# A change to a kernel

A Trainium2 kernel in raw Bass. Each change is traced through the code before it is run; then its result is given, and at the end why.

## The inputs

From the reference program:

~~~python
kernel_name = 'mk_flamingo_gated_d1_seqx_r4_1e13eb'
~~~

The reference program's inputs, by name, type and shape:

~~~text
x: float32 [2, 1024, 256]
ctx_1024: float32 [2, 77, 256]
g_xattn: float32 [1]
g_ffn: float32 [1]
L0_xattn_Wq: float32 [256, 512]
L0_xattn_Wk: float32 [256, 512]
L0_xattn_Wv: float32 [256, 512]
L0_xattn_Wo: float32 [512, 256]
L0_xattn_bo: float32 [256]
L0_ffn_w1: float32 [1024, 256]
L0_ffn_b1: float32 [1024]
L0_ffn_w2: float32 [256, 1024]
L0_ffn_b2: float32 [256]
~~~

## The kernel

This version passes the check below. Parts that the changes do not touch are left out, as marked.

~~~python
from contextlib import ExitStack
import concourse.bass as bass
from concourse import mybir
ALU = mybir.AluOpType
ACT = mybir.ActivationFunctionType
AX = mybir.AxisListType
F32 = mybir.dt.float32
BF16 = mybir.dt.bfloat16
F32R = mybir.dt.float32r
I8 = mybir.dt.int8
P = 128
B, N, D = 2, 1024, 256
M = 77
H, HD = 8, 64
INNER = H * HD
F = 1024
DK = D // P
PAIRS = H // 2
HALF = H // 2 * M
HM = H * M
MP = 2 * M
MW = 80
VW = 2 * MW
HMP = H * MW
MC = HMP // P
FC = F // P
TB = N // P
TILES = B * TB
TP = TILES // 2
SCALE = float(HD) ** -0.5
EPS = 1e-5
AQ, WQ = 16.0, 64.0
EARLY = 4
WARM = (5, 2)
assert M < MW and HMP % P == 0 and VW % 32 == 0
U_PIECES = ((0, 0, 128, 0, 0),
            (1, 0, 32, 0, 128), (1, 32, 32, 1, 0), (1, 64, 64, 1, 32),
            (2, 0, 64, 1, 96), (2, 64, 64, 2, 0),
            (3, 0, 64, 2, 64), (3, 64, 32, 2, 128), (3, 96, 32, 3, 0),
            (4, 0, 128, 3, 32))
PARTS = ((0, 0), (0, 1), (1, 0))
def flamingo_kernel(nc, x, ctx_in, g_xattn, g_ffn, wq, wk, wv, wo, bo, w1, b1, w2, b2, out):
    x_v = x.rearrange("b (p t) d -> p b t d", p=P)
    out_v = out.rearrange("b (p t) d -> p b t d", p=P)
    with ExitStack() as stack:
        def sb(name, shape, dt=F32):
            return stack.enter_context(nc.sbuf_tensor(name, shape, dt))
        def ps(name, shape):
            return stack.enter_context(nc.psum_tensor(name, shape, F32))
        def sem(name):
            return stack.enter_context(nc.semaphore(name))
# ... lines 52 to 57 left out
        w1_sb = sb("w1_sb", [P, FC, D])
# ... lines 59 to 65 left out
        bo_at = sb("bo_at", [P, P])
        first_row = sb("first_row", [P, P], BF16)
        warm = sb("warm", [P, 512], BF16)
        mhalf = sb("mhalf", [P, 2])
        ctxT = sb("ctxT", [P, DK, MP])
        wqT = sb("wqT", [P, PAIRS, D])
        kz = sb("kz", [P, B, PAIRS, MP])
# ... lines 73 to 75 left out
        w1q = sb("w1q", [P, FC, D], I8)
# ... lines 77 to 86 left out
        ve1 = sb("ve1", [P, TILES])
        nm1 = sb("nm1", [P, TILES])
        rstd1 = sb("rstd1", [P, TILES])
        nb1 = sb("nb1", [P, TILES])
# ... lines 91 to 94 left out
        den = sb("den", [P, 2, H])
        rden = sb("rden", [P, 2, H])
        pT = sb("pT", [P, 2, 2, HMP], F32R)
        pT_full = sb("pT_full", [P, HMP])
        st2 = sb("st2", [P, 2, 6])
        mv2 = sb("mv2", [P, 2, 2])
        ve2 = sb("ve2", [P, 2, 1])
# ... lines 102 to 108 left out
        tr_ps = ps("tr_ps", [P, 1024])
        h_ps = ps("h_ps", [P, 2, 512])
        of_ps = ps("of_ps", [P, 2, 512])
        pT_ps = tr_ps[:, 0:HMP]
# ... lines 113 to 115 left out
        ffn_ps = of_ps[:, 1, 0:D]
# ... lines 117 to 122 left out
        def yT_of(T):
            return yT_last[T] if T in yT_last else yT_ps
        def ffn_of(T):
            return ffn_last[T] if T in ffn_last else ffn_ps
        def head_blocks(z, j, q):
            at = q * (z.shape[3] // 2)
            return z[HD * q:HD * q + HD, :, 2 * j:2 * j + 2, at:at + M].rearrange("p b c m -> p c b m")
        def probs_v(T):
            return probs[:, T % 2, :].rearrange("p (h m) -> p h m", m=MW)[:, :, 0:M]
        def pair_bank(j, q):
            return tr_ps[HD * q:HD * q + HD, 512 * j:512 * j + 2 * MP].rearrange("p (c b m) -> p c b m", c=2, b=B)
        a_banks = {(0, 0): sc_ps[:, :, 0:HALF], (0, 1): of_ps[:, :, 0:HALF],
                   (1, 0): h_ps[:, :, 0:HALF], (1, 1): h_ps[:, :, 0:HALF]}
        def a_of(b, c, part):
            return a_sb[:, part, b, c, :].rearrange("p (a m) -> p a m", a=2)
        def u_of(b, n, part):
            return u_sb[:, part, MC * b + 2 * n:MC * b + min(2 * n + 2, MC), :].rearrange("p c n -> p (c n)")
        u_banks = {(0, 0): h_ps[:, 0, :], (0, 1): h_ps[:, 1, :], (0, 2): ffn_ps,
                   (1, 0): h_ps[:, 0, :], (1, 1): h_ps[:, 1, :], (1, 2): h_ps[:, 0, 0:D]}
        x_in = [sem(f"x_in{j}") for j in range(4)]
        ctx_in_sb = sem("ctx_in_sb")
        wk_in, wq_in, wv_in, wo_in, w1_in, w2_in = (sem(n) for n in ("wk_in", "wq_in", "wv_in", "wo_in", "w1_in", "w2_in"))
        g_in, bo_in, b1_in, b2_in = sem("g_in"), sem("bo_in"), sem("b1_in"), sem("b2_in")
        warm_set, zeroed, ident_set, consts, kz_zero, vz_zero, pad_set = (sem(n) for n in (
            "warm_set", "zeroed", "ident_set", "consts", "kz_zero", "vz_zero", "pad_set"))
# ... lines 148 to 151 left out
        v_psum, v01_ready, v23_ready = sem("v_psum"), sem("v01_ready"), sem("v23_ready")
        u_psum, u_high, u_ready = sem("u_psum"), sem("u_high"), sem("u_ready")
        tg_ready = sem("tg_ready")
        w1_rounded, w2_rounded, wT_psum, w1T_ready, w2T_ready = (sem(n) for n in (
            "w1_rounded", "w2_rounded", "wT_psum", "w1T_ready", "w2T_ready"))
        b1_step, b1_ready, b2_step, b2_ready = sem("b1_step"), sem("b1_ready"), sem("b2_step"), sem("b2_ready")
        st1_done, mv1_ready, ve1_ready, pow1_done, rstd1_ready = (sem(n) for n in (
            "st1_done", "mv1_ready", "ve1_ready", "pow1_done", "rstd1_ready"))
        xn_ready, xT_psum, xT_high, xT_ready = sem("xn_ready"), sem("xT_psum"), sem("xT_high"), sem("xT_ready")
        scores_ready, max_ready, centered, exp_done = sem("scores_ready"), sem("max_ready"), sem("centered"), sem("exp_done")
        den_ready, rden_ready, probs_ready = sem("den_ready"), sem("rden_ready"), sem("probs_ready")
        pT_psum, pT_high, pT_free, pT_low = sem("pT_psum"), sem("pT_high"), sem("pT_free"), sem("pT_low")
        attn_psum, x1_ready = sem("attn_psum"), sem("x1_ready")
        st2_done, mv2_ready, ve2_ready, rstd2_ready, nb2_ready = (sem(n) for n in (
            "st2_done", "mv2_ready", "ve2_ready", "rstd2_ready", "nb2_ready"))
# ... lines 167 to 169 left out
        block = stack.enter_context(nc.Block())
        def live(T):
            return 0 <= T < TILES
        @block.sync
        def _(sp):
            sp.dma_start(ctx_sb[:, :, :], ctx_in.rearrange("b m d -> m b d")).then_inc(ctx_in_sb, 16)
            sp.dma_start(wk_sb[:, :, :], wk.rearrange("(c p) n -> p c n", p=P)).then_inc(wk_in, 16)
            sp.dma_start(wq_sb[:, :, :], wq.rearrange("(c p) n -> p c n", p=P)).then_inc(wq_in, 16)
            sp.dma_start(x_sb[:, 0:2, :], x_v[:, 0, 0:2, :]).then_inc(x_in[0], 16)
            sp.dma_start(wv_sb[:, :, :], wv.rearrange("(c p) n -> p c n", p=P)).then_inc(wv_in, 16)
            sp.dma_start(x_sb[:, 2:4, :], x_v[:, 0, 2:4, :]).then_inc(x_in[1], 16)
            sp.dma_start(wo_sb[:, :, :], wo.rearrange("(c p) n -> p c n", p=P)).then_inc(wo_in, 16)
            sp.dma_start(g_sb[:, 0:1], g_xattn.rearrange("(a n) -> a n", a=1).to_broadcast([P, 1])).then_inc(g_in, 16)
            sp.dma_start(g_sb[:, 1:2], g_ffn.rearrange("(a n) -> a n", a=1).to_broadcast([P, 1])).then_inc(g_in, 16)
            sp.wait_ge(consts, 4)
            sp.dma_start(bo_pad[0:1, :], bo.rearrange("(a n) -> a n", a=1)).then_inc(bo_in, 16)
            sp.dma_start(x_sb[:, 4:8, :], x_v[:, 0, 4:8, :]).then_inc(x_in[2], 16)
            sp.dma_start(w1_sb[:, :, :].rearrange("p (q e) d -> p q e d", e=2),
                         w1.rearrange("(q p e) d -> p q e d", p=P, e=2)).then_inc(w1_in, 16)
            sp.dma_start(x_sb[:, 8:16, :], x_v[:, 1, :, :]).then_inc(x_in[3], 16)
            sp.dma_start(w2_sb[:, :, :], w2.rearrange("(c p) n -> p c n", p=P)).then_inc(w2_in, 16)
            sp.dma_start(b1_sb[:, :].rearrange("p (q e) -> p q e", e=2),
                         b1.rearrange("(q p e) -> p q e", p=P, e=2)).then_inc(b1_in, 16)
            sp.dma_start(b2_sb[:, :], b2.rearrange("(a n) -> a n", a=1)).then_inc(b2_in, 16)
            for p in range(TP - 1):
                b, t = 2 * p // TB, 2 * p % TB
                sp.wait_ge(result_ready, 2 * p + 2)
                sp.dma_start(out_v[:, b, t:t + 2, :], x_sb[:, 2 * p:2 * p + 2, :]).then_inc(stored, 16)
            for T in range(TILES - 2, TILES):
                sp.wait_ge(result_ready, T + 1)
                sp.dma_start(out_v[:, T // TB, T % TB, :], x_sb[:, T, :]).then_inc(stored, 16)
            sp.wait_ge(stored, 16 * (TP + 1))
        @block.gpsimd
        def _(pool):
            nc.gpsimd.memset(ident[:, :], 0.0).then_inc(zeroed, 1)
            nc.gpsimd.memset(bo_at[:, :], 0.0).then_inc(zeroed, 1)
            nc.gpsimd.memset(first_row[:, :], 0.0).then_inc(zeroed, 1)
            pool.wait_ge(zeroed, 3)
            nc.gpsimd.affine_select(out=ident[:, :], in_=ident[:, :], compare_op=ALU.not_equal, fill=1.0, base=0,
                                    pattern=[[-1, P]], channel_multiplier=1).then_inc(ident_set, 1)
            pool.wait_ge(ident_set, 1)
            nc.gpsimd.tensor_copy(ident_b[:, :], ident[:, :]).then_inc(consts, 1)
            nc.gpsimd.memset(bo_at[0:1, M:M + 1], 1.0).then_inc(consts, 1)
            nc.gpsimd.memset(first_row[0:1, :], 1.0).then_inc(consts, 1)
            nc.gpsimd.memset(bo_pad[:, :], 0.0).then_inc(consts, 1)
            nc.gpsimd.memset(mhalf[:, :], -0.5).then_inc(consts, 1)
            nc.gpsimd.memset(b2_row[:, :], 0.0).then_inc(consts, 1)
            def rstd_first(j):
                t = slice(2 * j, 2 * j + 2)
                pool.wait_ge(mv1_ready, 2 * j + 2)
                if j == 0:
                    pool.wait_ge(consts, 5)
                nc.gpsimd.tensor_scalar(ve1[:, t], mv1[:, t, 1], EPS, 1.0, ALU.add, ALU.mult).then_inc(ve1_ready, 1)
                nc.gpsimd.tensor_scalar(nm1[:, t], mv1[:, t, 0], -1.0, 1.0, ALU.mult, ALU.mult).then_inc(ve1_ready, 1)
                pool.wait_ge(ve1_ready, 2 * j + 2)
                nc.gpsimd.tensor_tensor(rstd1[:, t], ve1[:, t], mhalf[:, :], ALU.pow).then_inc(pow1_done, 1)
                pool.wait_ge(pow1_done, j + 1)
                nc.gpsimd.tensor_tensor(nb1[:, t], nm1[:, t], rstd1[:, t], ALU.mult).then_inc(rstd1_ready, 1)
            def normalise_first(T):
                pool.wait_ge(rstd1_ready, T // 2 + 1)
                if T >= 2:
                    pool.wait_ge(xT_psum, T - 1)
                nc.gpsimd.tensor_scalar(xn[:, T % 2, :], x_sb[:, T, :], rstd1[:, T:T + 1], nb1[:, T:T + 1],
                                        ALU.mult, ALU.add).then_inc(xn_ready, 1)
            def softmax_scale(T):
                pool.wait_ge(rden_ready, T + 1)
                nc.gpsimd.tensor_tensor(probs_v(T), probs_v(T), rden[:, T % 2, :].unsqueeze(2).to_broadcast([P, H, M]),
                                        ALU.mult).then_inc(probs_ready, 1)
            def probsT_low(T):
                pool.wait_ge(pT_free, T + 1)
                nc.gpsimd.tensor_tensor(pT[:, T % 2, 1, :], pT_full[:, :], pT[:, T % 2, 0, :].bitcast(F32),
                                        ALU.subtract).then_inc(pT_low, 1)
            def normalise_second(T):
                i = T % 2
                pool.wait_ge(mv2_ready, T + 1)
                nc.gpsimd.tensor_scalar(ve2[:, i, :], mv2[:, i, 1:2], EPS, 1.0 / (AQ * AQ), ALU.add, ALU.mult).then_inc(ve2_ready, 1)
                pool.wait_ge(ve2_ready, T + 1)
                nc.gpsimd.tensor_tensor(rstd2[:, i, :], ve2[:, i, :], mhalf[:, 0:1], ALU.pow).then_inc(rstd2_ready, 1)
                pool.wait_ge(rstd2_ready, T + 1)
                nc.gpsimd.tensor_scalar(nb2[:, i, :], mv2[:, i, 0:1], rstd2[:, i, 0:1], -1.0, ALU.mult, ALU.mult).then_inc(nb2_ready, 1)
                pool.wait_ge(nb2_ready, T + 1)
                if T >= 2:
                    pool.wait_ge(yT_psum, T - 1)
                nc.gpsimd.tensor_scalar(yq[:, i, :], x_sb[:, T, :], rstd2[:, i, 0:1], nb2[:, i, 0:1],
                                        ALU.mult, ALU.add).then_inc(yq_ready, 1)
            def hidden_widen(k):
                p, half = k // 2, k % 2
                for n in range(2):
                    if k == FC * 2 - 1 and n == 1:
                        pool.wait_ge(hid_last, 1)
                    else:
                        pool.wait_ge(hid_rounded, 2 * k + n + 1)
                    c = 4 * half + 2 * n
                    nc.gpsimd.tensor_copy(hid[:, p, c:c + 2, :, :].rearrange("p c i r -> p (c i r)"),
                                          hid_q[:, (2 * k + n) % 4, :]).then_inc(hid_ready, 1)
            def hidden_bias():
                pool.wait_ge(b1_in, 16)
                nc.gpsimd.tensor_scalar(b1q[:, :], b1_sb[:, :], WQ, 1.0, ALU.mult, ALU.mult).then_inc(b1_step, 1)
                pool.wait_ge(b1_step, 1)
                nc.gpsimd.tensor_scalar(b1z[:, :], b1q[:, :], AQ / WQ, 1.0, ALU.mult, ALU.mult).then_inc(b1_ready, 1)
            def output_bias():
                pool.wait_ge(b2_in, 16)
                nc.gpsimd.tensor_scalar(b2q[:, :], b2_sb[:, :], WQ, 1.0, ALU.mult, ALU.mult).then_inc(b2_step, 1)
                pool.wait_ge(b2_step, 1)
                pool.wait_ge(consts, 6)
                nc.gpsimd.tensor_scalar(b2_row[0:1, :], b2q[:, :], 1.0 / WQ, 1.0, ALU.mult, ALU.mult).then_inc(b2_ready, 1)
            rstd_first(0)
            normalise_first(0)
            normalise_first(1)
            rstd_first(1)
            normalise_first(2)
            rstd_first(2)
            softmax_scale(0)
            normalise_first(3)
            for s in range(TILES + 4):
                if live(s - 1):
                    normalise_second(s - 1)
                if s == 0:
                    rstd_first(3)
                if s == 1:
                    rstd_first(4)
                if s < EARLY:
                    probsT_low(s)
                if live(s + 1):
                    softmax_scale(s + 1)
                if s == 2:
                    hidden_bias()
                    output_bias()
                if s in (3, 4, 5):
                    rstd_first(s + 2)
                if 0 <= s - 4:
                    hidden_widen(s - 4)
                if live(s + 4):
                    normalise_first(s + 4)
        @block.scalar
        def _(act):
            def xT_copy(T):
                act.wait_ge(xT_psum, T + 1)
                nc.scalar.copy(xT[:, T % 2, 0, :, :].rearrange("p c n -> p (c n)"), xT_ps).then_inc(xT_high, 1)
            def exponentials(T):
                act.wait_ge(centered, T + 1)
                nc.scalar.activation(probs_v(T), probs_v(T), ACT.Exp, scale=SCALE).then_inc(exp_done, 1)
            def a_copy(b, c):
                act.wait_ge(a_psum, DK * b + c + 1)
                nc.scalar.copy(a_of(b, c, 0), a_banks[b, c]).then_inc(a_high, 1)
            def u_copy(b, n):
                act.wait_ge(u_psum, 3 * b + n + 1)
                nc.scalar.copy(u_of(b, n, 0), u_banks[b, n]).then_inc(u_high, 1)
            def pT_copy(T):
                act.wait_ge(pT_psum, T + 1)
                nc.scalar.copy(pT[:, T % 2, 0, :], pT_ps).then_inc(pT_high, 1)
                if T < EARLY:
                    if T > 0:
                        act.wait_ge(pT_low, T)
                    nc.scalar.copy(pT_full[:, :], pT_ps).then_inc(pT_free, 1)
            def hidden_round(k, n):
                p, half = k // 2, k % 2
                act.wait_ge(hid_psum, 2 * k + n + 1)
                if 2 * k + n >= 4:
                    act.wait_ge(hid_ready, 2 * k + n - 3)
                for c in range(2):
                    chunk = 4 * half + 2 * n + c
                    ins = nc.scalar.activation(hid_q[:, (2 * k + n) % 4, D * c:D * c + D], h_ps[:, n, D * c:D * c + D],
                                               ACT.Relu, bias=b1z[:, chunk:chunk + 1])
                ins.then_inc(hid_rounded, 1)
            def rowsT_second(T):
                act.wait_ge(yT_psum, T + 1)
                nc.scalar.copy(x2T[:, T // 2, :, T % 2, :],
                               yT_of(T).bitcast(I8).rearrange("p (r c) -> p c r", c=DK)).then_inc(x2T_ready, 1)
            def round_weights(w_in, w_sb, w_q, done):
                act.wait_ge(w_in, 16)
                src, dst = w_sb[:, :, :].rearrange("p a b -> p (a b)"), w_q[:, :, :].rearrange("p a b -> p (a b)")
                for h in range(2):
                    nc.scalar.activation(dst[:, 1024 * h:1024 * h + 1024], src[:, 1024 * h:1024 * h + 1024], ACT.Copy,
                                         scale=WQ).then_inc(done, 1)
            def w1T_copy():
                act.wait_ge(wT_psum, 1)
                src = wT_ps.bitcast(I8).rearrange("p (n c) -> p c n", c=DK)
                for c in range(DK):
                    nc.scalar.activation(w1T[:, c, :], src[:, c, :], ACT.Copy, scale=1 / WQ).then_inc(w1T_ready, 1)
            def w2T_copy():
                act.wait_ge(wT_psum, 2)
                src = wT_ps.bitcast(I8).rearrange("p (q n e) -> p e q n", q=4, e=2)
                dst = w2T[:, :, :].rearrange("p (q e) n -> p e q n", e=2)
                for e in range(2):
                    nc.scalar.activation(dst[:, e, :, :], src[:, e, :, :], ACT.Copy, scale=1 / (WQ * AQ)).then_inc(w2T_ready, 1)
            act.wait_ge(ctxT_psum, 1)
            nc.scalar.copy(ctxT[:, :, :].rearrange("p c n -> p (c n)"), sc_ps[:, 0, 0:DK * MP]).then_inc(ctxT_ready, 1)
            act.wait_ge(kz_zero, 1)
            act.wait_ge(k_psum, 1)
            for q in range(2):
                nc.scalar.copy(head_blocks(kz, 0, q), pair_bank(0, q)).then_inc(k01_ready, 1)
            for j in range(2):
                act.wait_ge(wqT_psum, j + 1)
                nc.scalar.copy(wqT[:, 2 * j:2 * j + 2, :].rearrange("p c n -> p (c n)"), h_ps[:, j, :]).then_inc(wqT_ready, 1)
            a_copy(0, 0)
            a_copy(0, 1)
            act.wait_ge(xT_psum, 2)
            nc.scalar.copy(xT[:, :, 0, :, :].rearrange("p i c n -> p i (c n)"),
                           h_ps[:, 0, :].rearrange("p (i n) -> p i n", i=2)).then_inc(xT_high, 2)
            act.wait_ge(vz_zero, 1)
            act.wait_ge(v_psum, 1)
            for q in range(2):
                nc.scalar.copy(head_blocks(vz, 0, q), pair_bank(0, q)).then_inc(v01_ready, 1)
            act.wait_ge(g_in, 32)
            nc.scalar.activation(tg[:, :], g_sb[:, :], ACT.Tanh).then_inc(tg_ready, 1)
            exponentials(0)
            for n in range(3):
                u_copy(0, n)
            xT_copy(2)
            for s in range(TILES):
                if live(s + 1):
                    exponentials(s + 1)
                pT_copy(s)
                if live(s + 3):
                    xT_copy(s + 3)
                if s == 0:
                    a_copy(1, 0)
                    round_weights(w1_in, w1_sb, w1q, w1_rounded)
                if s == 1:
                    a_copy(1, 1)
                    w1T_copy()
                if s == 2:
                    u_copy(1, 0)
                    u_copy(1, 1)
                    round_weights(w2_in, w2_sb, w2q, w2_rounded)
                if s == 3:
                    u_copy(1, 2)
                    w2T_copy()
                if s == 4:
                    act.wait_ge(b1_ready, 1)
                if s >= 4:
                    hidden_round(s - 4, 0)
                if s >= 2:
# ... lines 404 to 418 left out
        def _(dve):
            nc.vector.memset(warm[:, :], 1.0).then_inc(warm_set, 1)
            nc.vector.memset(kz[:, :, :, :], 0.0).then_inc(kz_zero, 1)
            nc.vector.memset(vz[:, :, :, :], 0.0).then_inc(vz_zero, 1)
            for i in range(2):
                pads = probs[:, i, :].rearrange("p (h m) -> p h m", m=MW)
                nc.vector.memset(pads[:, 1:H, M:MW], 0.0).then_inc(pad_set, 1)
                nc.vector.memset(pads[:, 0, M:M + 1], 1.0).then_inc(pad_set, 1)
                nc.vector.memset(pads[:, 0, M + 1:MW], 0.0).then_inc(pad_set, 1)
            def stats_first(j):
                dve.wait_ge(x_in[min(j, 2) if j < 4 else 3], 16)
                for T in (2 * j, 2 * j + 1):
                    nc.vector.bn_stats(st1[:, T, :], x_sb[:, T, :]).then_inc(st1_done, 1)
                for T in (2 * j, 2 * j + 1):
                    dve.wait_ge(st1_done, T + 1)
                    nc.vector.bn_aggr(mv1[:, T, :], st1[:, T, :]).then_inc(mv1_ready, 1)
            def center(T):
                i = T % 2
                dve.wait_ge(scores_ready, T + 1)
                nc.vector.tensor_reduce(mx[:, i, :].rearrange("p (a h) -> p a h", a=2), sc_v, AX.X,
                                        ALU.max).then_inc(max_ready, 1)
                dve.wait_ge(max_ready, T + 1)
                if T >= 2:
                    dve.wait_ge(pT_psum, T - 1)
                nc.vector.tensor_tensor(probs_v(T).rearrange("p (a h) m -> p a h m", a=2), sc_v,
                                        mx[:, i, :].rearrange("p (a h) -> p a h", a=2).unsqueeze(3)
                                        .to_broadcast([P, 2, H // 2, M]), ALU.subtract).then_inc(centered, 1)
            def denominators(T):
                i = T % 2
                dve.wait_ge(exp_done, T + 1)
                nc.vector.tensor_reduce(den[:, i, :], probs_v(T), AX.X,
                                        ALU.add).then_inc(den_ready, 1)
                dve.wait_ge(den_ready, T + 1)
                nc.vector.reciprocal(rden[:, i, :], den[:, i, :]).then_inc(rden_ready, 1)
            def a_low(b, c):
                dve.wait_ge(a_high, DK * b + c + 1)
                nc.vector.tensor_tensor(a_of(b, c, 1), a_banks[b, c], a_of(b, c, 0).bitcast(F32), ALU.subtract).then_inc(a_ready, 1)
            def u_low(b, n):
                dve.wait_ge(u_high, 3 * b + n + 1)
                nc.vector.tensor_tensor(u_of(b, n, 1), u_banks[b, n], u_of(b, n, 0).bitcast(F32), ALU.subtract).then_inc(u_ready, 1)
            def rowsT_low(T):
                i = T % 2
                dve.wait_ge(xT_high, T + 1)
                nc.vector.tensor_tensor(xT[:, i, 1, :, :].rearrange("p c n -> p (c n)"), xT_ps,
                                        xT[:, i, 0, :, :].rearrange("p c n -> p (c n)").bitcast(F32),
                                        ALU.subtract).then_inc(xT_ready, 1)
            def probsT_low(T):
                dve.wait_ge(pT_high, T + 1)
                if live(T + 3):
                    dve.wait_ge(xT_high, T + 4)
                nc.vector.tensor_tensor(pT[:, T % 2, 1, :], pT_ps, pT[:, T % 2, 0, :].bitcast(F32),
                                        ALU.subtract).then_inc(pT_low, 1)
            def residual(T):
                dve.wait_ge(attn_psum, T + 1)
                nc.vector.scalar_tensor_tensor(out=x_sb[:, T, :], in0=attn_ps, scalar=tg[:, 0:1], in1=x_sb[:, T, :],
                                               op0=ALU.mult, op1=ALU.add).then_inc(x1_ready, 1)
            def stats_second(T):
                dve.wait_ge(x1_ready, T + 1)
                nc.vector.bn_stats(st2[:, T % 2, :], x_sb[:, T, :]).then_inc(st2_done, 1)
                dve.wait_ge(st2_done, T + 1)
                nc.vector.bn_aggr(mv2[:, T % 2, :], st2[:, T % 2, :]).then_inc(mv2_ready, 1)
            def result(T):
                dve.wait_ge(ffn_psum, T + 1)
                nc.vector.scalar_tensor_tensor(out=x_sb[:, T, :], in0=ffn_of(T), scalar=tg[:, 1:2], in1=x_sb[:, T, :],
                                               op0=ALU.mult, op1=ALU.add).then_inc(result_ready, 1)
            stats_first(0)
            dve.wait_ge(k_psum, 2)
            dve.wait_ge(kz_zero, 1)
            for q in range(2):
                nc.vector.tensor_copy(head_blocks(kz, 1, q), pair_bank(1, q)).then_inc(k23_ready, 1)
            a_low(0, 0)
            stats_first(1)
            a_low(0, 1)
            dve.wait_ge(xT_high, 2)
            nc.vector.tensor_tensor(xT[:, :, 1, :, :].rearrange("p i c n -> p i (c n)"),
                                    h_ps[:, 0, :].rearrange("p (i n) -> p i n", i=2),
                                    xT[:, :, 0, :, :].rearrange("p i c n -> p i (c n)").bitcast(F32),
                                    ALU.subtract).then_inc(xT_ready, 2)
            dve.wait_ge(v_psum, 2)
            dve.wait_ge(vz_zero, 1)
            for q in range(2):
                nc.vector.tensor_copy(head_blocks(vz, 1, q), pair_bank(1, q)).then_inc(v23_ready, 1)
            stats_first(2)
            center(0)
            denominators(0)
            for n in range(3):
                u_low(0, n)
            rowsT_low(2)
            center(1)
            dve.wait_ge(tg_ready, 1)
            for s in range(TILES):
                if live(s - 1):
                    residual(s - 1)
                    stats_second(s - 1)
                if live(s + 1):
                    denominators(s + 1)
                if s == 0:
                    stats_first(3)
                if s == 1:
                    stats_first(4)
                if s in (3, 4, 5):
                    stats_first(s + 2)
                if s >= EARLY:
                    probsT_low(s)
                if live(s + 3):
                    rowsT_low(s + 3)
                if s in (0, 1):
                    a_low(1, s)
                if s == 2:
                    u_low(1, 0)
                    u_low(1, 1)
                if s == 3:
                    u_low(1, 2)
                if live(s - 6):
                    result(s - 6)
                if live(s + 2):
                    center(s + 2)
            residual(TILES - 1)
            stats_second(TILES - 1)
            for T in range(TILES - 6, TILES - 2):
                result(T)
            last = FC - 1
            dve.wait_ge(hid_psum, 4 * TP)
            dve.wait_ge(hid_ready, 4 * TP - 4)
            for c in range(2):
                chunk = FC - 2 + c
                ins = nc.vector.tensor_scalar(hid_q[:, 3, D * c:D * c + D], h_ps[:, 1, D * c:D * c + D],
                                              b1z[:, chunk:chunk + 1], 0.0, ALU.add, ALU.max)
            ins.then_inc(hid_last, 1)
            for T in range(TILES - 2, TILES):
                result(T)
        @block.tensor
        def _(pe):
            def warm_up(times):
                for _ in range(times):
                    nc.tensor.matmul(of_ps[:, 1, :], warm[:, 0:P], warm[:, :], start=True, stop=True)
            def keysT(w, done, pairs):
                for j in pairs:
                    at = 512 * (j // 2) + MP * (j % 2)
                    for c in range(DK):
                        ins = nc.tensor.matmul(tr_ps[:, at:at + MP], w[:, c, P * j:P * j + P], ctxT[:, c, :],
                                               start=(c == 0), stop=(c == DK - 1))
                ins.then_inc(done, 1)
            def score_weights(b, c):
                for j in range(PAIRS):
                    at = MP * (j % 2)
                    ins = nc.tensor.matmul(a_banks[b, c][:, j // 2, at:at + MP], wqT[:, j, P * c:P * c + P], kz[:, b, j, :],
                                           start=True, stop=True)
                    if (b, c, j) == (0, 0, 1):
                        pe.wait_ge(wqT_ready, 2)
                        pe.wait_ge(k23_ready, 2)
                ins.then_inc(a_psum, 1)
            def output_weights(b, n):
                for c, row, rows, j, col in U_PIECES:
                    if c // 2 != n:
                        continue
                    dst = u_banks[b, n][:, D * (c % 2):D * (c % 2) + D]
                    ins = nc.tensor.matmul(dst[row:row + rows, :], vz[:, b, j, col:col + rows], wo_sb[:, j, :],
                                           start=True, stop=(c > 0), tile_position=(0, row))
                    if c == 0:
                        ins = nc.tensor.matmul(dst, bo_at[:, :], bo_pad[:, :], start=False, stop=True)
                ins.then_inc(u_psum, 1)
            def probsT_read(T):
                if T < EARLY:
                    pe.wait_ge(pT_free, T + 1)
                else:
                    pe.wait_ge(pT_low, T + 1)
            def rowsT(T):
                pe.wait_ge(xn_ready, T + 1)
                pe.wait_ge(xT_ready, T)
                if T >= 4:
                    probsT_read(T - 4)
                for c in range(DK):
                    ins = nc.tensor.transpose(xT_ps[:, P * c:P * c + P], xn[:, T % 2, P * c:P * c + P], ident[:, :])
                ins.then_inc(xT_psum, 1)
            def scores(T):
                pe.wait_ge(xT_high, T + 1)
                if T >= 1:
                    pe.wait_ge(centered, T)
                if T == TB:
                    pe.wait_ge(a_ready, 2 * DK)
                for p, q in PARTS:
                    if p == 1:
                        pe.wait_ge(xT_ready, T + 1)
                    for c in range(DK):
                        for a in range(2):
                            first, last = (c, p, q) == (0, *PARTS[0]), (c, p, q) == (DK - 1, *PARTS[-1])
                            ins = nc.tensor.matmul(sc_ps[:, a, 0:HALF], xT[:, T % 2, p, c, :],
                                                   a_sb[:, q, T // TB, c, HALF * a:HALF * a + HALF], start=first, stop=last)
                ins.then_inc(scores_ready, 1)
            def probsT(T):
                pe.wait_ge(probs_ready, T + 1)
                if T > 0:
                    probsT_read(T - 1)
                else:
                    pe.wait_ge(pad_set, 6)
                pe.wait_ge(xT_ready, min(T + 3, TILES))
                for c in range(MC):
                    ins = nc.tensor.transpose(pT_ps[:, P * c:P * c + P], probs[:, T % 2, P * c:P * c + P], ident[:, :])
                ins.then_inc(pT_psum, 1)
            def attend(T):
                pe.wait_ge(pT_high, T + 1)
                if T > 0:
                    pe.wait_ge(x1_ready, T)
                if T > 1:
                    pe.wait_ge(x2T_ready, T - 1)
                if T % TB == 0:
                    pe.wait_ge(u_ready, 3 * (T // TB + 1))
                for p, q in PARTS:
                    if p == 1:
                        pe.wait_ge(pT_low, T + 1)
                    for c in range(MC):
                        first, last = (c, p, q) == (0, *PARTS[0]), (c, p, q) == (MC - 1, *PARTS[-1])
                        ins = nc.tensor.matmul(attn_ps, pT[:, T % 2, p, P * c:P * c + P], u_sb[:, q, MC * (T // TB) + c, :],
                                               start=first, stop=last)
                ins.then_inc(attn_psum, 1)
            def quantisedT(T):
                pe.wait_ge(yq_ready, T + 1)
                pe.wait_ge(x1_ready, min(T + 2, TILES))
                ins = nc.tensor.transpose(yT_of(T).bitcast(BF16), yq[:, T % 2, :].bitcast(BF16), ident_b[:, :])
                ins.then_inc(yT_psum, 1)
            def hidden(k):
                p, half = k // 2, k % 2
                pe.wait_ge(x2T_ready, 2 * p + 2)
                if k == 0:
                    pe.wait_ge(w1T_ready, 2)
                    pe.wait_ge(u_ready, 6)
                for n in range(2):
                    if k > 0:
                        pe.wait_ge(hid_rounded, 2 * k + n - 1)
                    for c in range(2):
                        chunk = 4 * half + 2 * n + c
                        for d in range(DK):
                            ins = nc.tensor.matmul(h_ps[:, n, D * c:D * c + D], w1T[:, d, P * chunk:P * chunk + P],
                                                   x2T[:, p, d, :, :].rearrange("p i r -> p (i r)"),
                                                   start=(d == 0), stop=(d == DK - 1))
                    ins.then_inc(hid_psum, 1)
            def ffn_half(T, half):
                p, i = T // 2, T % 2
                pe.wait_ge(hid_ready, 4 * p + 2 * half + 2)
                for c in range(4 * half, 4 * half + 4):
                    nc.tensor.matmul(ffn_of(T), hid[:, p, c, i, :], w2T[:, c, :], start=(c == 0), stop=False)
            def ffn_bias(T):
                nc.tensor.matmul(ffn_of(T), first_row[:, :], b2_row[:, :], start=False, stop=True).then_inc(ffn_psum, 1)
            def ffn_out(T):
                if T == 0:
                    pe.wait_ge(w2T_ready, 2)
                    pe.wait_ge(b2_ready, 1)
                    pe.wait_ge(consts, 6)
                elif T not in ffn_last:
                    pe.wait_ge(result_ready, T)
                ffn_half(T, 0)
                ffn_half(T, 1)
                ffn_bias(T)
            def weights1T():
                pe.wait_ge(w1_rounded, 2)
                pe.wait_ge(u_ready, 3)
                pe.wait_ge(consts, 1)
                for n in range(FC):
                    ins = nc.tensor.transpose(wT_ps.bitcast(BF16)[:, P * n:P * n + P], w1q[:, n, :].bitcast(BF16), ident_b[:, :])
                ins.then_inc(wT_psum, 1)
            def weights2T():
                pe.wait_ge(w2_rounded, 2)
                pe.wait_ge(w1T_ready, 2)
                for q in range(4):
                    for o in range(DK):
                        n = DK * q + o
                        ins = nc.tensor.transpose(wT_ps.bitcast(BF16)[:, P * n:P * n + P],
                                                  w2q[:, o, D * q:D * q + D].bitcast(BF16), ident_b[:, :])
                ins.then_inc(wT_psum, 1)
# ... lines 689 to 724 left out
            pe.wait_ge(v01_ready, 2)
            pe.wait_ge(bo_in, 16)
            output_weights(0, 0)
            pe.wait_ge(v23_ready, 2)
            output_weights(0, 1)
            output_weights(0, 2)
            rowsT(2)
            scores(1)
            for s in range(TILES):
                if live(s + 3):
                    rowsT(s + 3)
                if s == 0:
                    pe.wait_ge(u_ready, 2)
                    score_weights(1, 0)
                probsT(s)
                if s == 1:
                    pe.wait_ge(a_ready, 3)
                    score_weights(1, 1)
                    weights1T()
                if s == 2:
                    pe.wait_ge(a_ready, 4)
                    output_weights(1, 0)
                    output_weights(1, 1)
                if s == 3:
                    pe.wait_ge(u_ready, 4)
                    output_weights(1, 2)
                    weights2T()
                if s >= 4:
                    hidden(s - 4)
                if s >= 2:
                    quantisedT(s - 2)
                if s >= 6:
                    ffn_out(s - 6)
# ... lines 758 to 761 left out
            quantisedT(TILES - 2)
            ffn_out(TILES - 6)
            hidden(TILES - 3)
            pe.wait_ge(x1_ready, TILES)
            ffn_out(TILES - 5)
            quantisedT(TILES - 1)
            hidden(TILES - 2)
            ffn_out(TILES - 4)
            hidden(TILES - 1)
# ... lines 771 to 777 left out
_INS = ['x', 'ctx_1024', 'g_xattn', 'g_ffn', 'L0_xattn_Wq', 'L0_xattn_Wk', 'L0_xattn_Wv', 'L0_xattn_Wo', 'L0_xattn_bo',
        'L0_ffn_w1', 'L0_ffn_b1', 'L0_ffn_w2', 'L0_ffn_b2']
_OUTS = [((2, 1024, 256), 'float32')]
def kernel(**inputs):
# ... lines 782 to 787 left out
    for name in _INS:
        a = _np.ascontiguousarray(inputs[name])
        arrays[f"in_{name}_dram"] = a
        args.append(nc.dram_tensor(f"in_{name}_dram", a.shape, _mybir.dt.from_np(a.dtype), kind="ExternalInput").ap())
    for i, (shape, dtype) in enumerate(_OUTS):
        dt = _mybir.dt.from_np(_np.dtype(dtype))
        args.append(nc.dram_tensor(f"out_{i}_dram", shape, dt, kind="ExternalOutput").ap())
# ... lines 795 to 799 left out
~~~

## The check

Each version is built for the chip and then run in the instruction-level simulator with its race detector on. The run must end, and the outputs must be finite and agree with the reference within bounds. A version can fail by a data race, a semaphore race, a deadlock, NaN or inf, wrong values, a read of memory that it has not written, or a refusal by the build. The simulator fills memory that was never written with NaN and refuses most reads of bytes that still belong to an earlier tile.

## Change 1, to the kernel above

~~~diff
--- before.py
+++ after.py
@@ -30,8 +30,8 @@
 SCALE = float(HD) ** -0.5
 EPS = 1e-5
 AQ, WQ = 16.0, 64.0
-EARLY = 4
 WARM = (5, 2)
+FIRST_OF = (0, 2, 4, 8, 12)
 assert M < MW and HMP % P == 0 and VW % 32 == 0
 U_PIECES = ((0, 0, 128, 0, 0),
             (1, 0, 32, 0, 128), (1, 32, 32, 1, 0), (1, 64, 64, 1, 32),
@@ -66,7 +66,7 @@
         bo_at = sb("bo_at", [P, P])
         first_row = sb("first_row", [P, P], BF16)
         warm = sb("warm", [P, 512], BF16)
-        mhalf = sb("mhalf", [P, 2])
+        mhalf = sb("mhalf", [P, 4])
         ctxT = sb("ctxT", [P, DK, MP])
         wqT = sb("wqT", [P, PAIRS, D])
         kz = sb("kz", [P, B, PAIRS, MP])
@@ -95,7 +95,6 @@
         den = sb("den", [P, 2, H])
         rden = sb("rden", [P, 2, H])
         pT = sb("pT", [P, 2, 2, HMP], F32R)
-        pT_full = sb("pT_full", [P, HMP])
         st2 = sb("st2", [P, 2, 6])
         mv2 = sb("mv2", [P, 2, 2])
         ve2 = sb("ve2", [P, 2, 1])
@@ -138,7 +137,7 @@
         def u_of(b, n, part):
             return u_sb[:, part, MC * b + 2 * n:MC * b + min(2 * n + 2, MC), :].rearrange("p c n -> p (c n)")
         u_banks = {(0, 0): h_ps[:, 0, :], (0, 1): h_ps[:, 1, :], (0, 2): ffn_ps,
-                   (1, 0): h_ps[:, 0, :], (1, 1): h_ps[:, 1, :], (1, 2): h_ps[:, 0, 0:D]}
+                   (1, 0): h_ps[:, 0, :], (1, 1): h_ps[:, 1, :], (1, 2): ffn_ps}
         x_in = [sem(f"x_in{j}") for j in range(4)]
         ctx_in_sb = sem("ctx_in_sb")
         wk_in, wq_in, wv_in, wo_in, w1_in, w2_in = (sem(n) for n in ("wk_in", "wq_in", "wv_in", "wo_in", "w1_in", "w2_in"))
@@ -160,7 +159,7 @@
         xn_ready, xT_psum, xT_high, xT_ready = sem("xn_ready"), sem("xT_psum"), sem("xT_high"), sem("xT_ready")
         scores_ready, max_ready, centered, exp_done = sem("scores_ready"), sem("max_ready"), sem("centered"), sem("exp_done")
         den_ready, rden_ready, probs_ready = sem("den_ready"), sem("rden_ready"), sem("probs_ready")
-        pT_psum, pT_high, pT_free, pT_low = sem("pT_psum"), sem("pT_high"), sem("pT_free"), sem("pT_low")
+        pT_psum, pT_high, pT_low = sem("pT_psum"), sem("pT_high"), sem("pT_low")
         attn_psum, x1_ready = sem("attn_psum"), sem("x1_ready")
         st2_done, mv2_ready, ve2_ready, rstd2_ready, nb2_ready = (sem(n) for n in (
             "st2_done", "mv2_ready", "ve2_ready", "rstd2_ready", "nb2_ready"))
@@ -214,19 +213,19 @@
             nc.gpsimd.memset(bo_pad[:, :], 0.0).then_inc(consts, 1)
             nc.gpsimd.memset(mhalf[:, :], -0.5).then_inc(consts, 1)
             nc.gpsimd.memset(b2_row[:, :], 0.0).then_inc(consts, 1)
-            def rstd_first(j):
-                t = slice(2 * j, 2 * j + 2)
-                pool.wait_ge(mv1_ready, 2 * j + 2)
-                if j == 0:
+            def rstd_first(first, end):
+                t = slice(first, end)
+                pool.wait_ge(mv1_ready, end)
+                if first == 0:
                     pool.wait_ge(consts, 5)
                 nc.gpsimd.tensor_scalar(ve1[:, t], mv1[:, t, 1], EPS, 1.0, ALU.add, ALU.mult).then_inc(ve1_ready, 1)
                 nc.gpsimd.tensor_scalar(nm1[:, t], mv1[:, t, 0], -1.0, 1.0, ALU.mult, ALU.mult).then_inc(ve1_ready, 1)
-                pool.wait_ge(ve1_ready, 2 * j + 2)
-                nc.gpsimd.tensor_tensor(rstd1[:, t], ve1[:, t], mhalf[:, :], ALU.pow).then_inc(pow1_done, 1)
-                pool.wait_ge(pow1_done, j + 1)
-                nc.gpsimd.tensor_tensor(nb1[:, t], nm1[:, t], rstd1[:, t], ALU.mult).then_inc(rstd1_ready, 1)
+                pool.wait_ge(ve1_ready, 2 * len([T for T in FIRST_OF if T <= first]))
+                nc.gpsimd.tensor_tensor(rstd1[:, t], ve1[:, t], mhalf[:, 0:end - first], ALU.pow).then_inc(pow1_done, end - first)
+                pool.wait_ge(pow1_done, end)
+                nc.gpsimd.tensor_tensor(nb1[:, t], nm1[:, t], rstd1[:, t], ALU.mult).then_inc(rstd1_ready, end - first)
             def normalise_first(T):
-                pool.wait_ge(rstd1_ready, T // 2 + 1)
+                pool.wait_ge(rstd1_ready, T + 1)
                 if T >= 2:
                     pool.wait_ge(xT_psum, T - 1)
                 nc.gpsimd.tensor_scalar(xn[:, T % 2, :], x_sb[:, T, :], rstd1[:, T:T + 1], nb1[:, T:T + 1],
@@ -235,10 +234,6 @@
                 pool.wait_ge(rden_ready, T + 1)
                 nc.gpsimd.tensor_tensor(probs_v(T), probs_v(T), rden[:, T % 2, :].unsqueeze(2).to_broadcast([P, H, M]),
                                         ALU.mult).then_inc(probs_ready, 1)
-            def probsT_low(T):
-                pool.wait_ge(pT_free, T + 1)
-                nc.gpsimd.tensor_tensor(pT[:, T % 2, 1, :], pT_full[:, :], pT[:, T % 2, 0, :].bitcast(F32),
-                                        ALU.subtract).then_inc(pT_low, 1)
             def normalise_second(T):
                 i = T % 2
                 pool.wait_ge(mv2_ready, T + 1)
@@ -273,30 +268,26 @@
                 pool.wait_ge(b2_step, 1)
                 pool.wait_ge(consts, 6)
                 nc.gpsimd.tensor_scalar(b2_row[0:1, :], b2q[:, :], 1.0 / WQ, 1.0, ALU.mult, ALU.mult).then_inc(b2_ready, 1)
-            rstd_first(0)
+            rstd_first(0, 2)
             normalise_first(0)
             normalise_first(1)
-            rstd_first(1)
+            rstd_first(2, 4)
             normalise_first(2)
-            rstd_first(2)
+            normalise_first(3)
+            rstd_first(4, 8)
             softmax_scale(0)
-            normalise_first(3)
             for s in range(TILES + 4):
                 if live(s - 1):
                     normalise_second(s - 1)
-                if s == 0:
-                    rstd_first(3)
-                if s == 1:
-                    rstd_first(4)
-                if s < EARLY:
-                    probsT_low(s)
                 if live(s + 1):
                     softmax_scale(s + 1)
+                if s == 1:
+                    rstd_first(8, 12)
                 if s == 2:
                     hidden_bias()
                     output_bias()
-                if s in (3, 4, 5):
-                    rstd_first(s + 2)
+                if s == 5:
+                    rstd_first(12, 16)
                 if 0 <= s - 4:
                     hidden_widen(s - 4)
                 if live(s + 4):
@@ -318,10 +309,6 @@
             def pT_copy(T):
                 act.wait_ge(pT_psum, T + 1)
                 nc.scalar.copy(pT[:, T % 2, 0, :], pT_ps).then_inc(pT_high, 1)
-                if T < EARLY:
-                    if T > 0:
-                        act.wait_ge(pT_low, T)
-                    nc.scalar.copy(pT_full[:, :], pT_ps).then_inc(pT_free, 1)
             def hidden_round(k, n):
                 p, half = k // 2, k % 2
                 act.wait_ge(hid_psum, 2 * k + n + 1)
@@ -373,30 +360,34 @@
                 nc.scalar.copy(head_blocks(vz, 0, q), pair_bank(0, q)).then_inc(v01_ready, 1)
             act.wait_ge(g_in, 32)
             nc.scalar.activation(tg[:, :], g_sb[:, :], ACT.Tanh).then_inc(tg_ready, 1)
+            round_weights(w1_in, w1_sb, w1q, w1_rounded)
             exponentials(0)
-            for n in range(3):
-                u_copy(0, n)
+            u_copy(0, 0)
             xT_copy(2)
+            u_copy(0, 1)
+            u_copy(0, 2)
             for s in range(TILES):
+                if s == 0:
+                    pT_copy(0)
                 if live(s + 1):
                     exponentials(s + 1)
-                pT_copy(s)
+                if s > 0:
+                    pT_copy(s)
                 if live(s + 3):
                     xT_copy(s + 3)
                 if s == 0:
                     a_copy(1, 0)
-                    round_weights(w1_in, w1_sb, w1q, w1_rounded)
                 if s == 1:
                     a_copy(1, 1)
                     w1T_copy()
                 if s == 2:
                     u_copy(1, 0)
-                    u_copy(1, 1)
                     round_weights(w2_in, w2_sb, w2q, w2_rounded)
                 if s == 3:
-                    u_copy(1, 2)
+                    u_copy(1, 1)
                     w2T_copy()
                 if s == 4:
+                    u_copy(1, 2)
                     act.wait_ge(b1_ready, 1)
                 if s >= 4:
                     hidden_round(s - 4, 0)
@@ -425,11 +416,11 @@
                 nc.vector.memset(pads[:, 1:H, M:MW], 0.0).then_inc(pad_set, 1)
                 nc.vector.memset(pads[:, 0, M:M + 1], 1.0).then_inc(pad_set, 1)
                 nc.vector.memset(pads[:, 0, M + 1:MW], 0.0).then_inc(pad_set, 1)
-            def stats_first(j):
-                dve.wait_ge(x_in[min(j, 2) if j < 4 else 3], 16)
-                for T in (2 * j, 2 * j + 1):
+            def stats_first(first, end):
+                dve.wait_ge(x_in[min(first // 2, 2) if first < TB else 3], 16)
+                for T in range(first, end):
                     nc.vector.bn_stats(st1[:, T, :], x_sb[:, T, :]).then_inc(st1_done, 1)
-                for T in (2 * j, 2 * j + 1):
+                for T in range(first, end):
                     dve.wait_ge(st1_done, T + 1)
                     nc.vector.bn_aggr(mv1[:, T, :], st1[:, T, :]).then_inc(mv1_ready, 1)
             def center(T):
@@ -464,7 +455,7 @@
                                         ALU.subtract).then_inc(xT_ready, 1)
             def probsT_low(T):
                 dve.wait_ge(pT_high, T + 1)
-                if live(T + 3):
+                if 0 < T and live(T + 3):
                     dve.wait_ge(xT_high, T + 4)
                 nc.vector.tensor_tensor(pT[:, T % 2, 1, :], pT_ps, pT[:, T % 2, 0, :].bitcast(F32),
                                         ALU.subtract).then_inc(pT_low, 1)
@@ -481,13 +472,13 @@
                 dve.wait_ge(ffn_psum, T + 1)
                 nc.vector.scalar_tensor_tensor(out=x_sb[:, T, :], in0=ffn_of(T), scalar=tg[:, 1:2], in1=x_sb[:, T, :],
                                                op0=ALU.mult, op1=ALU.add).then_inc(result_ready, 1)
-            stats_first(0)
+            dve.wait_ge(kz_zero, 1)
             dve.wait_ge(k_psum, 2)
-            dve.wait_ge(kz_zero, 1)
             for q in range(2):
                 nc.vector.tensor_copy(head_blocks(kz, 1, q), pair_bank(1, q)).then_inc(k23_ready, 1)
+            stats_first(0, 2)
             a_low(0, 0)
-            stats_first(1)
+            stats_first(2, 4)
             a_low(0, 1)
             dve.wait_ge(xT_high, 2)
             nc.vector.tensor_tensor(xT[:, :, 1, :, :].rearrange("p i c n -> p i (c n)"),
@@ -498,46 +489,43 @@
             dve.wait_ge(vz_zero, 1)
             for q in range(2):
                 nc.vector.tensor_copy(head_blocks(vz, 1, q), pair_bank(1, q)).then_inc(v23_ready, 1)
-            stats_first(2)
             center(0)
+            stats_first(4, 8)
             denominators(0)
-            for n in range(3):
-                u_low(0, n)
+            u_low(0, 0)
             rowsT_low(2)
             center(1)
+            u_low(0, 1)
+            u_low(0, 2)
             dve.wait_ge(tg_ready, 1)
             for s in range(TILES):
                 if live(s - 1):
                     residual(s - 1)
                     stats_second(s - 1)
+                if s == 0:
+                    probsT_low(0)
                 if live(s + 1):
                     denominators(s + 1)
                 if s == 0:
-                    stats_first(3)
-                if s == 1:
-                    stats_first(4)
-                if s in (3, 4, 5):
-                    stats_first(s + 2)
-                if s >= EARLY:
+                    stats_first(8, 12)
+                if s in (3, 4):
+                    stats_first(6 + 2 * s, 8 + 2 * s)
+                if s > 0:
                     probsT_low(s)
                 if live(s + 3):
                     rowsT_low(s + 3)
                 if s in (0, 1):
                     a_low(1, s)
-                if s == 2:
-                    u_low(1, 0)
-                    u_low(1, 1)
-                if s == 3:
-                    u_low(1, 2)
+                if s in (2, 3, 4):
+                    u_low(1, s - 2)
                 if live(s - 6):
                     result(s - 6)
                 if live(s + 2):
                     center(s + 2)
             residual(TILES - 1)
             stats_second(TILES - 1)
-            for T in range(TILES - 6, TILES - 2):
+            for T in range(TILES - 6, TILES - 3):
                 result(T)
-            last = FC - 1
             dve.wait_ge(hid_psum, 4 * TP)
             dve.wait_ge(hid_ready, 4 * TP - 4)
             for c in range(2):
@@ -545,7 +533,7 @@
                 ins = nc.vector.tensor_scalar(hid_q[:, 3, D * c:D * c + D], h_ps[:, 1, D * c:D * c + D],
                                               b1z[:, chunk:chunk + 1], 0.0, ALU.add, ALU.max)
             ins.then_inc(hid_last, 1)
-            for T in range(TILES - 2, TILES):
+            for T in range(TILES - 3, TILES):
                 result(T)
         @block.tensor
         def _(pe):
@@ -579,10 +567,7 @@
                         ins = nc.tensor.matmul(dst, bo_at[:, :], bo_pad[:, :], start=False, stop=True)
                 ins.then_inc(u_psum, 1)
             def probsT_read(T):
-                if T < EARLY:
-                    pe.wait_ge(pT_free, T + 1)
-                else:
-                    pe.wait_ge(pT_low, T + 1)
+                pe.wait_ge(pT_low, T + 1)
             def rowsT(T):
                 pe.wait_ge(xn_ready, T + 1)
                 pe.wait_ge(xT_ready, T)
@@ -642,7 +627,7 @@
                 pe.wait_ge(x2T_ready, 2 * p + 2)
                 if k == 0:
                     pe.wait_ge(w1T_ready, 2)
-                    pe.wait_ge(u_ready, 6)
+                    pe.wait_ge(u_ready, 5)
                 for n in range(2):
                     if k > 0:
                         pe.wait_ge(hid_rounded, 2 * k + n - 1)
@@ -662,7 +647,7 @@
                 nc.tensor.matmul(ffn_of(T), first_row[:, :], b2_row[:, :], start=False, stop=True).then_inc(ffn_psum, 1)
             def ffn_out(T):
                 if T == 0:
-                    pe.wait_ge(w2T_ready, 2)
+                    pe.wait_ge(u_ready, 6)
                     pe.wait_ge(b2_ready, 1)
                     pe.wait_ge(consts, 6)
                 elif T not in ffn_last:
@@ -725,18 +710,18 @@
             pe.wait_ge(v01_ready, 2)
             pe.wait_ge(bo_in, 16)
             output_weights(0, 0)
+            rowsT(2)
             pe.wait_ge(v23_ready, 2)
             output_weights(0, 1)
+            scores(1)
             output_weights(0, 2)
-            rowsT(2)
-            scores(1)
             for s in range(TILES):
                 if live(s + 3):
                     rowsT(s + 3)
+                probsT(s)
                 if s == 0:
                     pe.wait_ge(u_ready, 2)
                     score_weights(1, 0)
-                probsT(s)
                 if s == 1:
                     pe.wait_ge(a_ready, 3)
                     score_weights(1, 1)
@@ -744,13 +729,14 @@
                 if s == 2:
                     pe.wait_ge(a_ready, 4)
                     output_weights(1, 0)
+                if s == 3:
                     output_weights(1, 1)
-                if s == 3:
-                    pe.wait_ge(u_ready, 4)
-                    output_weights(1, 2)
                     weights2T()
                 if s >= 4:
                     hidden(s - 4)
+                if s == 4:
+                    pe.wait_ge(w2T_ready, 2)
+                    output_weights(1, 2)
                 if s >= 2:
                     quantisedT(s - 2)
                 if s >= 6:
@@ -762,9 +748,8 @@
             quantisedT(TILES - 2)
             ffn_out(TILES - 6)
             hidden(TILES - 3)
-            pe.wait_ge(x1_ready, TILES)
+            quantisedT(TILES - 1)
             ffn_out(TILES - 5)
-            quantisedT(TILES - 1)
             hidden(TILES - 2)
             ffn_out(TILES - 4)
             hidden(TILES - 1)
~~~

### Trace

1. The diff in order.
- Constants: `EARLY` goes, `FIRST_OF` comes, and `mhalf` widens to 4 columns. `pT_full` and `pT_free` go.
- `u_banks[1, 2]` moves from `h_ps` bank 0 to `ffn_ps`.
- Pool: `rstd_first(first, end)` changes the `ve1_ready`, `pow1_done` and `rstd1_ready` counts. Pool `probsT_low` is removed.
- ACT: the `pT_full` copy is removed, `round_weights(w1...)` moves ahead of `exponentials(0)`, `pT_copy(0)` precedes `exponentials(1)`, and the `u_copy` calls are spread.
- DVE: `stats_first(first, end)`, `probsT_low` for all T with no `xT_high` wait at T = 0, and `u_low` and `result` reordered.
- PE: `probsT_read` always waits on `pT_low`; `u_ready` thresholds change; `rowsT(2)` precedes `pe.wait_ge(v23_ready, 2)`; `scores(1)`, `score_weights(1, 0)`, `output_weights(1, 1)`, `(1, 2)` and the tail move.

2. Statistics counts. The calls are (0,2), (2,4), (4,8), (8,12), (12,16). Each adds 2 to `ve1_ready`, and the waits are 2, 4, 6, 8, 10 by `FIRST_OF`. `pow1_done` and `rstd1_ready` reach 2, 4, 8, 12, 16, so `rstd1_ready >= T + 1` covers each column. The widest read, `mhalf[:, 0:4]`, is filled by the fifth `consts` increment, awaited in the first call.
   DVE slices (0,2), (2,4), (4,8), (8,12), (12,14), (14,16) wait on `x_in` 0, 1, 2, 3, 3, 3, matching the loads. These counts agree.

3. Could the early order deadlock? `scores(1)` needs `xT_high` 3 and `xT_ready` 3. ACT gives `xT_copy(2)` after `exponentials(0)` and `u_copy(0, 0)`; DVE gives `rowsT_low(2)` after `u_low(0, 0)`. Those need `scores(0)` and `output_weights(0, 0)`, both earlier on PE. `round_weights` needs only the w1 load, which SP issues after `consts` 4. Pool's `rstd_first(4, 8)` needs DVE statistics that follow `center(0)`. No cycle appears.

4. The u and w banks in the steady loop. `hidden(0)` waits `u_ready` 5, covering (1,0) and (1,1), the last u users of `h_ps`. `output_weights(1, 2)` writes `ffn_ps` at s = 4 after `w2T_ready` 2, so the weight transposes have been read. `ffn_out(0)` waits `u_ready` 6, and `attend(8)` also waits 6. At s = 4 ACT runs `u_copy(1, 2)` before `hidden_round(0, 0)`, while PE issues `hidden(0)` first and needs nothing from that copy. The order is consistent.

5. The tail. `quantisedT(15)` itself waits `x1_ready` at min(17, 16) = 16, replacing the removed line. `result(13)` now follows the `hid_last` work, which needs `hid_psum` 32 and `hid_ready` 28; neither depends on `result(13)`, and after tile 0 `ffn_out` skips its `result_ready` wait only for tiles in `ffn_last`, whose members are in unprinted lines. `ffn_out(12)` and earlier have results 10 to 12 issued first. Nothing printed closes a cycle.

6. Where is `xT_ps`? Its definition is unprinted, but space limits it. Four tensors of two banks (`sc_ps`, `tr_ps`, `h_ps`, `of_ps`) use all 8 banks, so `xT_ps` is an alias with 256 columns. Score banks use 308 columns each, leaving 204. `h_ps` is filled by hidden sums, 512 columns a bank. `wT_ps` needs 512 fp32 columns and is guarded by `ffn_ps` waits, pointing to `of_ps` bank 1. `of_ps` bank 0 appears to hold the 256 attention columns and the 64-column `yT`. In `tr_ps`, columns 640 to 1023 lie beyond `pT_ps`. The guards `rowsT` → `probsT_read(T - 4)` and `probsT` → `xT_ready` also tie `xT_ps` to `tr_ps` bank 1. A window of 256 columns there starts no later than 768.

7. Is `rowsT(2)` still ordered after the vz reads? `pair_bank(1, q)` reads `tr_ps[..., 512:820]`, since 2 * `MP` = 308, on all 128 partitions over q = 0 and 1. A window starting at 640 to 768 overlaps it, at least in columns 768 to 819, and shares its bank in any case. Previously PE ran `pe.wait_ge(v23_ready, 2)`, two `output_weights` calls, then `rowsT(2)`. Now `rowsT(2)` stands before that wait.

8. Test for another order. `rowsT(2)` waits `xn_ready` 3 and `xT_ready` 2; T < 4 gives no `probsT_read`. On DVE, `then_inc(xT_ready, 2)` comes just before `dve.wait_ge(v_psum, 2)` and the two `head_blocks(vz, 1, q)` copies, so 2 is reached before the copies. `xn_ready` 3 comes from Pool, which needs `rstd1_ready` 3, hence `mv1_ready` 4, which DVE sets in `stats_first(2, 4)`, also earlier. `v01_ready` is ACT's, for bank 0. `bo_in` is a DMA. `output_weights(0, 0)` adds no wait. The first printed signals after the DVE copies are `v23_ready` and those from `center(0)` on; `rowsT(2)` awaits none of them. Lines 689 to 724 of PE are left out; the printed `v23_ready` wait would be redundant had they held one.

9. Result of that pair: PE transposes write `tr_ps` bank 1 while DVE may still read the same bank and columns. The Trainium skill says a TensorE write and a VectorE read in one bank and quadrant must be kept apart by semaphore, with wrong reads otherwise. Intervening matmul time on PE may hide it in a run, but time is no ordering.

10. The T = 0 exemption in `probsT_low`. After `pT_high` 1, DVE reads `pT_ps`, including bank 1, while ACT goes through `exponentials(1)` to `xT_copy(3)`, which reads `xT_ps` once `xT_psum` is 4. `rowsT(3)` precedes `probsT(0)` on PE, and `centered` 2 precedes `probsT_low(0)` on DVE, so nothing orders ACT's read against DVE's. The skill counts read against read on one bank as a collision too. This is a second, weaker exposure.

11. Weighing: counts, thresholds and liveness hold. The `rowsT(2)` write lost its `v23_ready` guard on every schedule and comes first in time; the T = 0 read pair follows. The remaining doubt is the unprinted PE lines and the inferred place of `xT_ps`. The forecast is a data race.

Verdict before the run: it fails with a data race (chance of passing: 17 in 100).

### Result

The version failed with a data race.

~~~text
PsumBankConflict: PSUM bank conflict (core 0): PE WRITE(tr_ps) and the earlier DVE READ(tr_ps) both use PSUM bank 3, partitions 0-31, and nothing orders them: the earlier instruction is DVE instruction #23 and engine PE is only synchronized with DVE instructions through #22.
Prior Instruction I-767 : DVE TensorCopy wait:S[vz_zero]>=1 out=[dt.float32@vz_set+320:[[1280, 64], [160, 2], [640, 2], [1, 77]]] in=[dt.float32@tr_ps_set+512:[[1024, 64], [1, 308]]]  update:S[v23_ready]++1
Current Instruction I-1259 :  PE Matmult wait:S[xT_ready]>=2 out=[dt.float32@tr_ps_set+640:[[1024, 128], [1, 128]]] in=[dt.float32@ident_set:[[128, 128], [1, 128]], dt.float32@xn_set:[[512, 128], [1, 128]]] start_tensor_calc=True stop_tensor_calc=True is_transpose=True tile_size=(128, 128) tile_position=(0, 0) 
~~~

## Trying a fix

Steps 7 to 9 found it: I-1259, the `rowsT(2)` transpose at `tr_ps` column 640, conflicts in bank 3 with DVE #23, I-767, whose `v23_ready` wait comes later. The wait must precede `rowsT(2)`. For step 10, `xT_copy(3)` must await `pT_low` 1, keeping DVE's read early.

~~~diff
--- before.py
+++ after.py
@@ -297,4 +297,6 @@
             def xT_copy(T):
                 act.wait_ge(xT_psum, T + 1)
+                if T == 3:
+                    act.wait_ge(pT_low, 1)
                 nc.scalar.copy(xT[:, T % 2, 0, :, :].rearrange("p c n -> p (c n)"), xT_ps).then_inc(xT_high, 1)
             def exponentials(T):
@@ -711,6 +713,6 @@
             pe.wait_ge(bo_in, 16)
             output_weights(0, 0)
+            pe.wait_ge(v23_ready, 2)
             rowsT(2)
-            pe.wait_ge(v23_ready, 2)
             output_weights(0, 1)
             scores(1)
~~~

Both DVE copies out of bank 3 now finish before the transposes. The new ACT wait needs `pT_high` 1, which `pT_copy(0)` supplies earlier on ACT, and no DVE wait before `probsT_low(0)` needs `xT_copy(3)`, so no cycle appears. `pT_low` counts come in order from DVE alone. The remaining risk is a fault that the first one hid, likely in the tail, where the places of the last tiles are left out; passing is still more likely. Chance of passing: 77 in 100.

The patched version passed the check.

The passing run bears out the move of `pe.wait_ge(v23_ready, 2)` ahead of `rowsT(2)`; it was not run on a chip. The patch cures the fault and gives up starting `rowsT(2)` before V's copies end. "`xT_copy(3)` must await `pT_low` 1" is too strong: a wait for `xT_high` 4 in DVE `probsT_low(0)` would also separate the two reads. Either order rules out their overlap, which the bank rule forbids, and no run tested the ACT hunk alone.

## Why change 1 failed

The deciding rule is that semaphores, directly or through a chain, must separate two engines' accesses to one PSUM bank and quadrant; the Trainium skill's PSUM page states it. Before the change, `pe.wait_ge(v23_ready, 2)` stood ahead of `rowsT(2)`. A chip would be exposed too, whenever the two overlap: that page reports collisions with wrong reads, and an early transpose also overwrites V columns not yet copied. How often timing would hide it is not run.

The trace in hindsight. The forecast was right. Steps 7 and 8 decided it. Step 3 is wrong in one point: `scores(1)` waits for `xT_high` 2, `xT_ready` 2 and `centered` 1, not for 3 and 3 (`scores(T)` waits for T + 1); its finding of no cycle does not rest on that. Step 6 inferred the place of `xT_ps` from space because its definition is left out; the message gives column 640, within its range. Step 8 allowed for a wait among the left-out PE lines; the message, with PE synchronized only through DVE #22, shows there was none that covered the copies. Step 5 leaned on the unprinted `ffn_last`; the failing run stopped before the tail, but the patched version keeps that tail and passed. Step 10's second exposure, DVE `probsT_low(0)` against ACT `xT_copy(3)` in one bank, was not reported in the failing run. The patched version orders that pair, so its pass does not show whether the check would have reported it.

To carry over. When a PSUM write moves earlier on PE, list the waits it now precedes. Then check, by bank and quadrant, whether the waits that remain ahead of it still place it, directly or through other semaphores, after every earlier read or write there by another engine.
